# A change to a kernel

A Trainium2 kernel in Tile for eight cores. Each change is traced through the code before it is run; then its result is given, and at the end why.

## The inputs

From the reference program:

~~~python
kernel_name = 'mk_adaln_ffn_d1_seqx_r4_4d2ea3'
~~~

The reference program's inputs, by name, type and shape, before any split over the cores:

~~~text
x: bfloat16 [8, 256, 512]
cond_2048: bfloat16 [8, 512]
L0_cond_W_emb: bfloat16 [512, 1024]
L0_cond_b_emb: bfloat16 [1024]
L0_cond_g_norm: bfloat16 [512]
L0_cond_W_qkv: bfloat16 [512, 1536]
L0_cond_g_q: bfloat16 [32]
L0_cond_g_k: bfloat16 [32]
L0_cond_W_out: bfloat16 [512, 512]
L0_ffn_w1: bfloat16 [1408, 512]
L0_ffn_w2: bfloat16 [512, 1408]
L0_ffn_w3: bfloat16 [1408, 512]
~~~

## The kernel

This version passes the check below.

~~~python
from concourse import mybir
from concourse.kernels.custom_comms.operand import get_peer_info
from concourse.libnrt import ArmIdentity
BF16 = mybir.dt.bfloat16
F16 = mybir.dt.float16
F32 = mybir.dt.float32
ALU = mybir.AluOpType
ACT = mybir.ActivationFunctionType
AX = mybir.AxisListType
ENG = mybir.EngineType
CORES = ("core_a", "core_b", "hbm")
GROUPS = [list(range(8))]
MAGIC = 1536.0
NW = 1408 * 512
PIECES = [(0, slice(0, 512)), (1, slice(0, 256)), (1, slice(256, 512))]
def input_shard_spec():
    return {
        "x": (CORES, None, None),
        "cond_2048": (CORES, None),
        "L0_ffn_w1": (CORES, None),
        "L0_ffn_w2": (CORES, None),
        "L0_ffn_w3": (CORES, None),
    }
def kernel(tc, ins, outs):
    nc = tc.nc
    x_d, cond_d = ins["x"], ins["cond_2048"]
    wemb_d, bemb_d, gn_d = ins["L0_cond_W_emb"], ins["L0_cond_b_emb"], ins["L0_cond_g_norm"]
    wqkv_d, gq_d, gk_d, wout_d = ins["L0_cond_W_qkv"], ins["L0_cond_g_q"], ins["L0_cond_g_k"], ins["L0_cond_W_out"]
    w1_d, w2_d, w3_d = ins["L0_ffn_w1"], ins["L0_ffn_w2"], ins["L0_ffn_w3"]
    out = outs[0]
    logical_pa = {a.logical: a.pa for a in (ArmIdentity(k, n=128) for k in range(128))}
    with tc.sbuf_pool(name="c", bufs=1) as cp, \
            tc.sbuf_pool(name="wk", bufs=2) as wk, \
            tc.psum_pool(name="pq", bufs=2) as pq, \
            tc.psum_pool(name="ps", bufs=2) as ps, \
            tc.psum_pool(name="pt", bufs=2) as pt, \
            tc.manual_schedule(engines={ENG.PE, ENG.Activation, ENG.DVE}):
        cvec = cp.tile([4, 128], BF16, name="cvec")
        nc.scalar.dma_start(out=cvec[:], in_=cond_d[0].rearrange("(a b) -> a b", b=128))
        x_sb = cp.tile([128, 2, 512], BF16, name="x_sb")
        nc.sync.dma_start(out=x_sb[:], in_=x_d[0].rearrange("(t p) d -> p t d", p=128))
        gvec = cp.tile([12, 128], BF16, name="gvec")
        nc.scalar.dma_start(out=gvec[0:4, :], in_=gn_d[:].rearrange("(a b) -> a b", b=128))
        nc.scalar.dma_start(out=gvec[4:12, :], in_=bemb_d[:].rearrange("(a b) -> a b", b=128))
        wemb = cp.tile([128, 4, 1024], BF16, name="wemb")
        we_r = wemb_d[:, :].rearrange("(b p) c -> p b c", p=128)
        for i in range(2):
            nc.sync.dma_start(out=wemb[:, :, i * 512:(i + 1) * 512], in_=we_r[:, :, i * 512:(i + 1) * 512])
        wqkv = cp.tile([128, 4, 1536], BF16, name="wqkv")
        wq_r = wqkv_d[:, :].rearrange("(b p) c -> p b c", p=128)
        def load_qk(h):
            for c in range(2):
                cs = slice(c * 512 + h * 256, c * 512 + h * 256 + 256)
                nc.sync.dma_start(out=wqkv[:, :, cs], in_=wq_r[:, :, cs])
        load_qk(0)
        w13s = cp.tile([88, 2, 2, 512], BF16, name="w13s")
        w2s = cp.tile([64, 1408], BF16, name="w2s")
        nc.sync.dma_start(out=w13s[:, 0], in_=w1_d[:, :].rearrange("(i p) d -> p i d", p=88))
        nc.sync.dma_start(out=w13s[:, 1], in_=w3_d[:, :].rearrange("(i p) d -> p i d", p=88))
        nc.sync.dma_start(out=w2s[:], in_=w2_d[:, :])
        load_qk(1)
        nc.sync.dma_start(out=wqkv[:, :, 1024:1536], in_=wq_r[:, :, 1024:1536])
        wout = cp.tile([128, 4, 512], BF16, name="wout")
        nc.sync.dma_start(out=wout[:], in_=wout_d[:, :].rearrange("(b p) c -> p b c", p=128))
        warm = cp.tile([128, 512], BF16, name="warm")
        nc.vector.memset(warm[:], 0.0)
        onesb = cp.tile([128, 128], BF16, name="onesb")
        nc.vector.memset(onesb[:], 1.0)
        ident = cp.tile([128, 128], BF16, name="ident")
        nc.gpsimd.affine_select(out=ident[:], in_=onesb[:], pattern=[[-1, 128]], compare_op=ALU.is_equal,
                                fill=0.0, base=0, channel_multiplier=1)
        qvec = cp.tile([2, 4, 32], BF16, name="qvec")
        nc.gpsimd.dma_start(out=qvec[0:1], in_=gq_d[None, None, :].broadcast_to([1, 4, 32]))
        nc.gpsimd.dma_start(out=qvec[1:2], in_=gk_d[None, None, :].broadcast_to([1, 4, 32]))
        ones = cp.tile([128, 128], F32, name="ones")
        nc.vector.memset(ones[:], 1.0)
        eps6 = cp.tile([128, 1], F32, name="eps6")
        nc.vector.memset(eps6[:], 1e-6)
        magic = cp.tile([128, 1], F32, name="magic")
        nc.vector.memset(magic[:], MAGIC)
        nmagic = cp.tile([128, 1], F32, name="nmagic")
        nc.vector.memset(nmagic[:], -MAGIC)
        ident16 = cp.tile([128, 128], F16, name="ident16")
        nc.gpsimd.tensor_copy(out=ident16[:], in_=ident[:])
        ind = cp.tile([128, 28], BF16, name="ind")
        nc.vector.memset(ind[:], 0.0)
        e4 = cp.tile([128, 4], BF16, name="e4")
        nc.vector.memset(e4[:], 1.0 / 32)
        e5 = cp.tile([128, 4], BF16, name="e5")
        nc.gpsimd.affine_select(out=e5[:], in_=e4[:], pattern=[[-32, 4]], compare_op=ALU.is_ge,
                                fill=0.0, base=0, channel_multiplier=1)
        nc.gpsimd.affine_select(out=ind[:, 12:16], in_=e5[:], pattern=[[32, 4]], compare_op=ALU.is_ge,
                                fill=0.0, base=31, channel_multiplier=-1)
        ones_big = cp.tile([16, 512], F16, name="ones_big")
        nc.vector.memset(ones_big[:], 1.0)
        bc = cp.tile([16, 4, 4, 32], F16, name="bc")
        nc.gpsimd.affine_select(out=bc[:].rearrange("p a b c -> p (a b) c"),
                                in_=ones_big[:].rearrange("p (a c) -> p a c", c=32),
                                pattern=[[-1, 16], [0, 32]],
                                compare_op=ALU.is_equal, fill=0.0, base=0, channel_multiplier=1)
        sums = cp.tile([128, 4], F32, name="sums")
        nc.vector.memset(sums[:], 0.0)
        v_sb = cp.tile([128, 2, 16, 33], BF16, name="v_sb")
        nc.gpsimd.memset(v_sb[:, :, :, 32:33], 1.0)
        nc.scalar.preload_act_table_set("natural_log_exp_and_others")
        def keep_warm(n, pool=None, tag="s"):
            w_ps = (pool or ps).tile([128, 512], F32, name="w_ps", tag=tag)
            for _ in range(n):
                nc.tensor.matmul(w_ps[:], lhsT=warm[:, 0:128], rhs=warm[:], start=True, stop=True)
        keep_warm(8)
        ssq = cp.tile([128, 2], F32, name="ssq")
        xr = cp.tile([128, 2, 512], BF16, name="xr")
        xrs = cp.tile([128, 2], F32, name="xrs")
        xln = cp.tile([128, 2], F32, name="xln")
        for t in range(2):
            junk = wk.tile([128, 512], BF16, name="junk", tag="junk")
            nc.scalar.activation(out=junk[:], in_=x_sb[:, t, :], func=ACT.Square, accum_out=ssq[:, t:t + 1])
        nc.scalar.activation(out=xln[:], in_=ssq[:], func=ACT.Ln, scale=1.0 / 512, bias=eps6[:])
        nc.scalar.activation(out=xrs[:], in_=xln[:], func=ACT.Exp, scale=-0.5)
        c_ps = pt.tile([128, 4], BF16, name="c_ps", tag="t")
        nc.tensor.transpose(c_ps[:], cvec[:], ident[0:4, 0:4])
        keep_warm(4)
        cond_b = cp.tile([128, 4], BF16, name="cond_b")
        nc.vector.tensor_copy(out=cond_b[:], in_=c_ps[:])
        xTa_ps = pt.tile([128, 3, 2, 128], BF16, name="xTa_ps", tag="t")
        xTb_ps = pt.tile([128, 2, 128], BF16, name="xTb_ps", tag="t")
        xT_ps = [xTa_ps[:, 0], xTa_ps[:, 1], xTa_ps[:, 2], xTb_ps[:]]
        xnT = cp.tile([128, 4, 256], BF16, name="xnT")
        for t in range(2):
            nc.vector.tensor_scalar(out=xr[:, t, :], in0=x_sb[:, t, :], scalar1=xrs[:, t:t + 1], scalar2=None,
                                    op0=ALU.mult)
            for b in range(4):
                nc.tensor.transpose(xT_ps[b][:, t, :], xr[:, t, b * 128:(b + 1) * 128], ident[:])
        ss_ps = pq.tile([128, 8], F32, name="ss_ps", tag="q")
        for c in range(8):
            for b in range(4):
                nc.tensor.matmul(ss_ps[:, c:c + 1], lhsT=wemb[:, b, c * 128:(c + 1) * 128],
                                 rhs=cond_b[:, b:b + 1], start=b == 0, stop=b == 3)
        g_ps = pq.tile([128, 12], BF16, name="g_ps", tag="q")
        nc.tensor.transpose(g_ps[:], gvec[:], ident[0:12, 0:12])
        gb = cp.tile([128, 12], F32, name="gb")
        nc.vector.tensor_copy(out=gb[:], in_=g_ps[:])
        ss = cp.tile([128, 8], F32, name="ss")
        nc.vector.tensor_tensor(out=ss[:], in0=ss_ps[:], in1=gb[:, 4:12], op=ALU.add)
        a_sc = cp.tile([128, 4], F32, name="a_sc")
        nc.vector.scalar_tensor_tensor(out=a_sc[:], in0=ss[:, 0:4], scalar=1.0, in1=gb[:, 0:4],
                                       op0=ALU.add, op1=ALU.mult)
        keep_warm(5)
        for b in range(3):
            nc.vector.tensor_scalar(out=xnT[:, b, :], in0=xT_ps[b].rearrange("p t c -> p (t c)"),
                                    scalar1=a_sc[:, b:b + 1], scalar2=ss[:, 4 + b:5 + b],
                                    op0=ALU.mult, op1=ALU.add)
        nc.scalar.activation(out=xnT[:, 3, :], in_=xT_ps[3].rearrange("p t c -> p (t c)"), func=ACT.Identity,
                             scale=a_sc[:, 3:4], bias=ss[:, 7:8])
        def abs_sum(eng, src, col):
            p, n = src.shape
            if eng is nc.scalar:
                junk2 = wk.tile([128, 1024], BF16, name="junk2", tag="junk2")
                nc.scalar.activation(out=junk2[0:p, 0:n], in_=src, func=ACT.Abs, accum_out=sums[0:p, col:col + 1])
            else:
                nc.vector.tensor_reduce(out=sums[0:p, col:col + 1], in_=src, axis=AX.X, op=ALU.add,
                                        apply_absolute_value=True)
        qk_ps, qk_sb, qkn_sb, rms, rstds, pTs, sq_sb, bc_pss = {}, {}, {}, {}, {}, {}, {}, {}
        o_tok = cp.tile([128, 2, 512], BF16, name="o_tok")
        oT = cp.tile([128, 4, 256], BF16, name="oT")
        def proj(g, h):
            if h == 0:
                qk_ps[g] = pq.tile([128, 512], F32, name="qk_ps", tag="q")
            for b in range(4):
                nc.tensor.matmul(qk_ps[g][:, h * 256:(h + 1) * 256],
                                 lhsT=wqkv[:, b, h * 512 + g * 128:h * 512 + (g + 1) * 128],
                                 rhs=xnT[:, b, :], start=b == 0, stop=b == 3)
        def evac(g, eng):
            qk_sb[g] = cp.tile([128, 512], BF16, name=f"qk_sb{g}")
            if eng is nc.scalar:
                nc.scalar.copy(out=qk_sb[g][:], in_=qk_ps[g][:])
            else:
                nc.vector.tensor_copy(out=qk_sb[g][:], in_=qk_ps[g][:])
        def squares(g, eng):
            sq_sb[g] = wk.tile([128, 512], BF16, name="sq", tag="sq")
            eng.tensor_tensor(out=sq_sb[g][:], in0=qk_sb[g][:], in1=qk_sb[g][:], op=ALU.mult)
        def sumsq(g):
            gg = g % 2
            if gg == 0:
                rms[g // 2] = pt.tile([16, 256], F32, name="rms_ps", tag="t")
            for h in range(2):
                o = 12 - 4 * (2 * h + gg)
                nc.tensor.matmul(rms[g // 2][:], lhsT=ind[:, o:o + 16], rhs=sq_sb[g][:, h * 256:(h + 1) * 256],
                                 start=(gg == 0 and h == 0), stop=(gg == 1 and h == 1))
        def rstd_of(half):
            rln = wk.tile([16, 256], F32, name="rln", tag="rln")
            nc.scalar.activation(out=rln[:], in_=rms[half][:], func=ACT.Ln, bias=eps6[0:16, :])
            rstd = cp.tile([16, 256], F16, name=f"rstd{half}")
            nc.scalar.activation(out=rstd[:], in_=rln[:], func=ACT.Exp, scale=-0.5)
            rstds[half] = rstd
        def vproj(t):
            v_ps2 = pq.tile([128, 512], F32, name="v_ps2", tag="q")
            for b in range(4):
                nc.tensor.matmul(v_ps2[:], lhsT=xnT[:, b, t * 128:(t + 1) * 128], rhs=wqkv[:, b, 1024:1536],
                                 start=b == 0, stop=b == 3)
            nc.vector.tensor_copy(out=v_sb[:, t, :, 0:32], in_=v_ps2[:].rearrange("p (h d) -> p h d", d=32))
        def spread(g):
            bc_ps = pq.tile([128, 512], F32, name="bc_ps", tag="q")
            bc_pss[g] = bc_ps
            for h in range(2):
                nc.tensor.matmul(bc_ps[:, h * 256:(h + 1) * 256],
                                 lhsT=bc[:, 2 * h + g % 2].rearrange("p a b -> p (a b)"), rhs=rstds[g // 2][:],
                                 start=True, stop=True)
        def qknorm(g):
            bc_ps = bc_pss[g]
            qkn = cp.tile([128, 512], BF16, name=f"qkn{g}")
            qkn_sb[g] = qkn
            nc.vector.scalar_tensor_tensor(out=qkn[:, 0:256], in0=qk_sb[g][:, 0:256], scalar=gqk[:, 0:1],
                                           in1=bc_ps[:, 0:256], op0=ALU.mult, op1=ALU.mult)
            nc.vector.tensor_tensor(out=qkn[:, 256:512], in0=qk_sb[g][:, 256:512], in1=bc_ps[:, 256:512],
                                    op=ALU.mult)
        def scores(g, pr):
            qkn = qkn_sb[g]
            s_ps = ps.tile([128, 2, 512], F32, name="s_ps", tag="s")
            for kt in range(2):
                for i in range(2):
                    r = 32 * (2 * pr + i)
                    nc.tensor.matmul(s_ps[:, i, kt * 256:(kt + 1) * 256],
                                     lhsT=qkn[r:r + 32, 256 + kt * 128:256 + (kt + 1) * 128],
                                     rhs=qkn[r:r + 32, 0:256], start=True, stop=True)
            pT = wk.tile([128, 2, 512], BF16, name="pT", tag="pT", bufs=4)
            nc.scalar.activation(out=pT[:], in_=s_ps[:], func=ACT.Exp)
            pTs[g, pr] = pT
        o_pss = {}
        def pv(g, pr):
            if pr == 0:
                o_pss[g] = pt.tile([128, 2, 4, 33], F32, name="o_ps", tag="t")
            o_ps = o_pss[g]
            for j in (2 * pr, 2 * pr + 1):
                pT = pTs[g, j // 2]
                for t in range(2):
                    for kt in range(2):
                        nc.tensor.matmul(o_ps[:, t, j, :],
                                         lhsT=pT[:, j % 2, kt * 256 + t * 128:kt * 256 + (t + 1) * 128],
                                         rhs=v_sb[:, kt, 4 * g + j, :], start=kt == 0, stop=kt == 1)
        def normalise(g):
            o_ps = o_pss[g]
            rc = wk.tile([128, 2, 4, 1], F32, name="rc", tag="rc")
            nc.vector.reciprocal(out=rc[:], in_=o_ps[:, :, :, 32:33])
            for t in range(2):
                nc.vector.tensor_tensor(
                    out=o_tok[:, t, g * 128:(g + 1) * 128].rearrange("p (j d) -> p j d", d=32),
                    in0=o_ps[:, t, :, 0:32], in1=rc[:, t].broadcast_to([128, 4, 32]), op=ALU.mult)
        def flip(g):
            oT_ps = pt.tile([128, 256], BF16, name="oT_ps", tag="t")
            for t in range(2):
                nc.tensor.transpose(oT_ps[:, t * 128:(t + 1) * 128], o_tok[:, t, g * 128:(g + 1) * 128], ident[:])
            nc.vector.tensor_copy(out=oT[:, g, :], in_=oT_ps[:])
        pay13 = [cp.tile([128, 2, 4, 88], BF16, name=f"pay13{i}") for i in range(2)]
        pay2 = cp.tile([128, 11, 64], BF16, name="pay2")
        wall13 = [cp.tile([128, 8, 2, 4, 88], BF16, name=f"wall13{i}") for i in range(2)]
        wall2 = cp.tile([128, 8, 11, 64], BF16, name="wall2")
        mean = cp.tile([128, 4], F32, name="mean")
        nmean = cp.tile([128, 4], F32, name="nmean")
        rmean = cp.tile([128, 4], F32, name="rmean")
        mine = cp.tile([128, 4], F32, name="mine")
        every = cp.tile([128, 8, 4], F32, name="every")
        wqs = {}
        def send_sums():
            tot_ps = pt.tile([128, 4], F32, name="tot_ps", tag="t")
            nc.tensor.matmul(tot_ps[:], lhsT=ones[:], rhs=sums[:], start=True, stop=True)
            nc.vector.tensor_copy(out=mine[:, 0:3], in_=tot_ps[:, 0:3])
            nc.vector.tensor_tensor(out=mine[:, 3:4], in0=tot_ps[:, 3:4], in1=mine[:, 2:3], op=ALU.add)
            with tc.collective(replica_groups=GROUPS, shared_outs=[every[:]], sems=1) as cc:
                inc = cc.remote_dma_broadcast_einops(every[:], mine[:], remote_sem=cc.sems[0],
                                                     repeat="R p f -> S p R f")
                cc.wait_inc(cc.sems[0], inc, acquire=[every[:]])
        def means():
            nc.vector.tensor_reduce(out=mean[:], in_=every[:].rearrange("p r f -> p f r"), axis=AX.X, op=ALU.add)
            nc.vector.tensor_scalar(out=mean[:], in0=mean[:], scalar1=1.0 / NW, scalar2=1e-5, op0=ALU.mult,
                                    op1=ALU.max)
            nc.vector.tensor_scalar(out=nmean[:], in0=mean[:], scalar1=-1.0, scalar2=None, op0=ALU.mult)
            nc.vector.reciprocal(out=rmean[:], in_=mean[:])
        def wquant13(i):
            wcl = wk.tile([88, 2, 512], BF16, name="wcl", tag="wcl")
            wq = wk.tile([88, 2, 512], F16, name="wq", tag="wq")
            for w in range(2):
                nc.vector.tensor_scalar(out=wcl[:, w], in0=w13s[:, w, i], scalar1=mean[0:88, w:w + 1],
                                        scalar2=nmean[0:88, w:w + 1], op0=ALU.min, op1=ALU.max)
                nc.gpsimd.tensor_scalar(out=wq[:, w], in0=wcl[:, w], scalar1=rmean[0:88, w:w + 1],
                                        scalar2=MAGIC, op0=ALU.mult, op1=ALU.add)
            wqs[i] = wq
        def wflip13(i, eng):
            wt_ps = pt.tile([128, 2, 4, 88], F16, name="wt_ps", tag="t")
            for w in range(2):
                for b in range(4):
                    nc.tensor.transpose(wt_ps[:, w, b, :], wqs[i][:, w, b * 128:(b + 1) * 128], ident16[0:88, 0:88])
            dst, src = (z[:].rearrange("p w b c -> p (w b c)") for z in (pay13[i], wt_ps))
            if eng is nc.scalar:
                nc.scalar.activation(out=dst, in_=src, func=ACT.Identity, bias=nmagic[:])
            else:
                nc.vector.tensor_scalar(out=dst, in0=src, scalar1=MAGIC, scalar2=None, op0=ALU.subtract)
        def wquant2():
            wcl2 = cp.tile([64, 1408], BF16, name="wcl2")
            wq2 = cp.tile([64, 2, 8, 88], F16, name="wq2")
            nc.vector.tensor_scalar(out=wcl2[:], in0=w2s[:], scalar1=mean[0:64, 3:4], scalar2=nmean[0:64, 3:4],
                                    op0=ALU.min, op1=ALU.max)
            for i in range(2):
                nc.gpsimd.tensor_scalar(out=wq2[:, i], in0=wcl2[:].rearrange("p (r i c) -> p i r c", i=2, c=88)[:, i],
                                        scalar1=rmean[0:64, 3:4], scalar2=MAGIC, op0=ALU.mult, op1=ALU.add)
            wqs[2] = wq2
        def wflip2():
            wt_ps = pt.tile([128, 11, 64], F16, name="wt2_ps", tag="t")
            src = wqs[2][:].rearrange("p i r c -> p (i r c)")
            for j in range(11):
                nc.tensor.transpose(wt_ps[:, j, :], src[:, j * 128:(j + 1) * 128], ident16[0:64, 0:64])
            nc.scalar.activation(out=pay2[:].rearrange("p j c -> p (j c)"),
                                 in_=wt_ps[:].rearrange("p j c -> p (j c)"), func=ACT.Identity, bias=nmagic[:])
        def send_weights():
            with tc.collective(replica_groups=GROUPS, shared_outs=[w[:] for w in (*wall13, wall2)], sems=3) as cc:
                incs = []
                for k, (dst, src) in enumerate(zip((*wall13, wall2), (*pay13, pay2))):
                    d = dst[:].rearrange("p r j c -> p r (j c)") if k == 2 else dst[:].rearrange("p r w b c -> p r (w b c)")
                    s = src[:].rearrange("p j c -> p (j c)") if k == 2 else src[:].rearrange("p w b c -> p (w b c)")
                    incs.append(cc.remote_dma_broadcast_einops(d, s, remote_sem=cc.sems[k],
                                                               repeat="R p f -> S p R f"))
                for k, dst in enumerate((*wall13, wall2)):
                    cc.wait_inc(cc.sems[k], incs[k], acquire=[dst[:]])
        abs_sum(nc.scalar, w13s[:, 0].rearrange("p i d -> p (i d)"), 0)
        abs_sum(nc.vector, w13s[:, 1].rearrange("p i d -> p (i d)"), 1)
        proj(0, 0)
        proj(0, 1)
        evac(0, nc.scalar)
        squares(0, nc.vector)
        proj(1, 0)
        proj(1, 1)
        evac(1, nc.scalar)
        abs_sum(nc.vector, w2s[:, 0:704], 2)
        squares(1, nc.vector)
        abs_sum(nc.scalar, w2s[:, 704:1408], 3)
        sumsq(0)
        proj(2, 0)
        proj(2, 1)
        sumsq(1)
        rstd_of(0)
        evac(2, nc.vector)
        squares(2, nc.gpsimd)
        q_ps = pt.tile([128, 2], BF16, name="q_ps", tag="t")
        nc.tensor.transpose(q_ps[:], qvec[:].rearrange("p a b -> p (a b)"), ident[0:2, 0:2])
        gq_b = cp.tile([128, 2], F32, name="gq_b")
        nc.vector.tensor_copy(out=gq_b[:], in_=q_ps[:])
        gqk = cp.tile([128, 1], F32, name="gqk")
        nc.vector.scalar_tensor_tensor(out=gqk[:], in0=gq_b[:, 0:1], scalar=32 ** -0.5, in1=gq_b[:, 1:2],
                                       op0=ALU.mult, op1=ALU.mult)
        send_sums()
        proj(3, 0)
        proj(3, 1)
        evac(3, nc.scalar)
        squares(3, nc.gpsimd)
        spread(0)
        qknorm(0)
        spread(1)
        scores(0, 0)
        qknorm(1)
        scores(0, 1)
        sumsq(2)
        vproj(0)
        means()
        scores(1, 0)
        sumsq(3)
        rstd_of(1)
        vproj(1)
        wquant13(0)
        scores(1, 1)
        spread(2)
        qknorm(2)
        pv(0, 0)
        pv(0, 1)
        scores(2, 0)
        spread(3)
        qknorm(3)
        normalise(0)
        wflip13(0, nc.scalar)
        wquant13(1)
        scores(2, 1)
        flip(0)
        pv(1, 0)
        pv(1, 1)
        keep_warm(1, pq, "q")
        scores(3, 0)
        normalise(1)
        wflip13(1, nc.vector)
        keep_warm(1, pq, "q")
        scores(3, 1)
        wquant2()
        flip(1)
        pv(2, 0)
        pv(2, 1)
        keep_warm(2, pq, "q")
        normalise(2)
        flip(2)
        pv(3, 0)
        keep_warm(3, pq, "q")
        pv(3, 1)
        wflip2()
        send_weights()
        keep_warm(2, pq, "q")
        normalise(3)
        flip(3)
        fins = [cp.tile([128, cs.stop - cs.start], BF16, name=f"fin{k}") for k, (_, cs) in enumerate(PIECES)]
        st = [dict(), dict()]
        def outproj(t):
            tk = slice(t * 128, (t + 1) * 128)
            y_ps = pq.tile([128, 512], F32, name="y_ps", tag="q")
            for g in range(4):
                nc.tensor.matmul(y_ps[:], lhsT=oT[:, g, tk], rhs=wout[:, g, :], start=g == 0, stop=g == 3)
                if g == 0:
                    for g2 in range(3):
                        nc.tensor.matmul(y_ps[:, g2 * 128:(g2 + 1) * 128], lhsT=oT[:, g2, tk], rhs=ident[:],
                                         start=False, stop=False, skip_group_check=True)
                if g == 2:
                    nc.tensor.matmul(y_ps[:, 384:512], lhsT=oT[:, 3, tk], rhs=ident[:],
                                     start=False, stop=False, skip_group_check=True)
            st[t].update(y=y_ps)
        def yquant(t):
            y_ps = st[t]["y"]
            am = wk.tile([128, 1], F32, name="am", tag="am")
            nc.vector.tensor_reduce(out=am[:], in_=y_ps[:], axis=AX.X, op=ALU.max, apply_absolute_value=True)
            dq = wk.tile([128, 1], F32, name="dq", tag="dq")
            nc.vector.tensor_scalar(out=dq[:], in0=am[:], scalar1=1e-5, scalar2=1.0 / 127, op0=ALU.max, op1=ALU.mult)
            sc = wk.tile([128, 1], F32, name="sc", tag="sc")
            nc.vector.reciprocal(out=sc[:], in_=dq[:])
            yq = wk.tile([128, 512], F16, name="yq", tag="yq")
            nc.scalar.activation(out=yq[:], in_=y_ps[:], func=ACT.Identity, scale=sc[:], bias=magic[:])
            c13 = wk.tile([128, 2], F32, name="c13", tag="c13")
            nc.vector.tensor_scalar(out=c13[:], in0=mean[:, 0:2], scalar1=dq[:], scalar2=None, op0=ALU.mult)
            st[t].update(c13=c13, yq=yq)
        def yflip(t):
            yq = st[t]["yq"]
            yT_ps = pt.tile([128, 4, 128], F16, name="yT_ps", tag="t")
            for b in range(4):
                nc.tensor.transpose(yT_ps[:, b, :], yq[:, b * 128:(b + 1) * 128], ident16[:])
            xq = wk.tile([128, 4, 128], BF16, name="xq", tag="xq")
            nc.vector.tensor_scalar(out=xq[:], in0=yT_ps[:], scalar1=MAGIC, scalar2=127.0,
                                    op0=ALU.subtract, op1=ALU.min)
            hh = wk.tile([128, 1408], F32, name="hh", tag="hh")
            hm = wk.tile([128, 4], F32, name="hm", tag="hm")
            st[t].update(xq=xq, hh=hh, hm=hm)
        def up(t, c):
            s = st[t]
            c13, xq, hh, hm = s["c13"], s["xq"], s["hh"], s["hm"]
            rs = slice(4 * (c % 2), 4 * (c % 2) + 4)
            h_ps = ps.tile([128, 2, 512], F32, name="h_ps", tag="s")
            for w in range(2):
                for b in range(4):
                    nc.tensor.matmul(h_ps[:, w, 0:352].rearrange("p (r c) -> p r c", r=4), lhsT=xq[:, b, :],
                                     rhs=wall13[c // 2][:, rs, w, b, :], start=b == 0, stop=b == 3)
            sg = wk.tile([128, 352], F32, name="sg", tag="sg")
            nc.scalar.activation(out=sg[:], in_=h_ps[:, 0, 0:352], func=ACT.Silu, scale=c13[:, 0:1])
            cs = slice(c * 352, (c + 1) * 352)
            nc.vector.tensor_tensor(out=hh[:, cs], in0=h_ps[:, 1, 0:352], in1=sg[:], op=ALU.mult)
            nc.vector.tensor_reduce(out=hm[:, c:c + 1], in_=hh[:, cs], axis=AX.X, op=ALU.max,
                                    apply_absolute_value=True)
        def hquant(t, split):
            s = st[t]
            c13, hh, hm = s["c13"], s["hh"], s["hm"]
            ha = wk.tile([128, 1], F32, name="ha", tag="ha")
            nc.vector.tensor_reduce(out=ha[:], in_=hm[:], axis=AX.X, op=ALU.max)
            hs = wk.tile([128, 1], F32, name="hs", tag="hs")
            nc.vector.tensor_scalar(out=hs[:], in0=ha[:], scalar1=c13[:, 1:2], scalar2=1e-5, op0=ALU.mult, op1=ALU.max)
            hr = wk.tile([128, 1], F32, name="hr", tag="hr")
            nc.vector.reciprocal(out=hr[:], in_=hs[:])
            hf = wk.tile([128, 1], F32, name="hf", tag="hf")
            nc.vector.tensor_scalar(out=hf[:], in0=hr[:], scalar1=127.0, scalar2=c13[:, 1:2], op0=ALU.mult, op1=ALU.mult)
            hq = wk.tile([128, 1408], F16, name="hq", tag="hq")
            nc.scalar.activation(out=hq[:, split:1408], in_=hh[:, split:1408], func=ACT.Identity, scale=hf[:],
                                 bias=magic[:])
            if split:
                nc.vector.tensor_scalar(out=hq[:, 0:split], in0=hh[:, 0:split], scalar1=hf[:], scalar2=MAGIC,
                                        op0=ALU.mult, op1=ALU.add)
            ho = wk.tile([128, 1], F32, name="ho", tag="ho")
            nc.vector.tensor_scalar(out=ho[:], in0=hs[:], scalar1=1.0 / 127, scalar2=mean[:, 3:4],
                                    op0=ALU.mult, op1=ALU.mult)
            hT = wk.tile([128, 11, 128], BF16, name="hT", tag="hT")
            s.update(hq=hq, ho=ho, hT=hT)
        def hflip(t, lo, hi):
            hq, hT = st[t]["hq"], st[t]["hT"]
            hT_ps = pt.tile([128, 4, 128], F16, name="hT_ps", tag="t")
            for j in range(lo, hi):
                nc.tensor.transpose(hT_ps[:, j - lo, :], hq[:, j * 128:(j + 1) * 128], ident16[:])
            nc.vector.tensor_scalar(out=hT[:, lo:hi, :], in0=hT_ps[:, 0:hi - lo, :], scalar1=MAGIC,
                                    scalar2=127.0, op0=ALU.subtract, op1=ALU.min)
        def down(t, lo, hi, cs=slice(0, 512)):
            if lo == 0:
                st[t]["o2", cs.start] = pq.tile([128, 512], F32, name="o2_ps", tag="q")
            rs = slice(cs.start // 64, cs.stop // 64)
            for j in range(lo, hi):
                nc.tensor.matmul(st[t]["o2", cs.start][:, cs].rearrange("p (r c) -> p r c", c=64),
                                 lhsT=st[t]["hT"][:, j, :], rhs=wall2[:, rs, j, :], start=j == 0, stop=j == 10)
        def finish(k):
            t, cs = PIECES[k]
            nc.vector.scalar_tensor_tensor(out=fins[k][:], in0=st[t]["o2", cs.start][:, cs], scalar=st[t]["ho"][:],
                                           in1=x_sb[:, t, cs], op0=ALU.mult, op1=ALU.add)
        outproj(0)
        yquant(0)
        outproj(1)
        keep_warm(4)
        yflip(0)
        yquant(1)
        up(0, 0)
        yflip(1)
        up(0, 1)
        up(0, 2)
        up(0, 3)
        up(1, 0)
        hquant(0, 704)
        up(1, 1)
        up(1, 2)
        hflip(0, 0, 4)
        hflip(0, 4, 8)
        up(1, 3)
        hflip(0, 8, 11)
        down(0, 0, 11)
        hquant(1, 896)
        finish(0)
        hflip(1, 0, 4)
        hflip(1, 4, 8)
        down(1, 0, 4, PIECES[1][1])
        hflip(1, 8, 11)
        down(1, 4, 11, PIECES[1][1])
        finish(1)
        down(1, 0, 11, PIECES[2][1])
        finish(2)
        gats = [cp.tile([128, 8, cs.stop - cs.start], BF16, name=f"gat{k}") for k, (_, cs) in enumerate(PIECES)]
        with tc.collective(replica_groups=GROUPS, shared_outs=[g[:] for g in gats], sems=len(PIECES)) as cc:
            for arm in tc.SwitchCoreId([ENG.Pool, ENG.SP], n=128):
                rank = arm.logical % 8
                base = arm.logical - rank
                root = logical_pa[base]
                if rank == 0:
                    cc.wait_entry_barrier(synchronizes=[g[:] for g in gats])
                for k, (t, cs) in enumerate(PIECES):
                    if rank:
                        peer = get_peer_info(arm.pa, root)
                        cc.remote_dma(gats[k][:, rank, :], fins[k][:], remote_sem=cc.sems[k], pid=peer.peer_pid,
                                      routing_id=peer.peer_routing_id, dma_engine_mask=peer.peer_dma_mask)
                    else:
                        ot = out[:, t * 128:(t + 1) * 128, cs].rearrange("r p d -> p r d")
                        nc.sync.dma_start(out=ot[:, 0, :], in_=fins[k][:])
                        inc = sum(get_peer_info(logical_pa[base + r], root).peer_dma_mask.bit_count()
                                  for r in range(1, 8))
                        cc.wait_inc(cc.sems[k], inc, acquire=[gats[k][:]])
                        nc.sync.dma_start(out=ot[:, 1:8, :], in_=gats[k][:, 1:8, :])
~~~

## The check

Each version is built for the chip and then run in the instruction-level simulator with its race detector on. The run must end, and the outputs must be finite and agree with the reference within bounds. A version can fail by a data race, a semaphore race, a deadlock, NaN or inf, wrong values, a read of memory that it has not written, or a refusal by the build. The simulator fills memory that was never written with NaN and refuses most reads of bytes that still belong to an earlier tile. Tile gives a tile its slot at its first write; tiles of one tag take their slots in the order in which the code first writes them, while other ready work may be reordered; a deadlock over slots is found when the kernel is built. The race detector takes semaphore waits and drains, with what follows from them, as order. Queue order serves between TensorE's matmuls and transposes, except in the row-tile case below; on another engine it does not order a compute instruction's write after an earlier compute instruction's read, whatever the distance. It also counts as data races, when nothing orders them, two engines on one PSUM bank and 32-partition quadrant, reads included; two matmuls from different row tiles of one tiling mode into one bank and quadrant; and two Pool instructions in which different Q7 cores both read or both write the same 16 partitions, the cores being counted from each operand's start partition. A wait on an engine's compute instruction covers its earlier compute instructions. Most reads of SBUF or PSUM bytes last written under another tensor's name are refused, padding included.

## Change 1, to the kernel above

~~~diff
--- before.py
+++ after.py
@@ -1,3 +1,4 @@
+from contextlib import ExitStack
 from concourse import mybir
 from concourse.kernels.custom_comms.operand import get_peer_info
 from concourse.libnrt import ArmIdentity
@@ -12,7 +13,7 @@
 GROUPS = [list(range(8))]
 MAGIC = 1536.0
 NW = 1408 * 512
-PIECES = [(0, slice(0, 512)), (1, slice(0, 256)), (1, slice(256, 512))]
+PIECES = [(0, slice(0, 256)), (0, slice(256, 512)), (1, slice(0, 256)), (1, slice(256, 512))]
 def input_shard_spec():
     return {
         "x": (CORES, None, None),
@@ -29,7 +30,7 @@
     w1_d, w2_d, w3_d = ins["L0_ffn_w1"], ins["L0_ffn_w2"], ins["L0_ffn_w3"]
     out = outs[0]
     logical_pa = {a.logical: a.pa for a in (ArmIdentity(k, n=128) for k in range(128))}
-    with tc.sbuf_pool(name="c", bufs=1) as cp, \
+    with ExitStack() as stack, tc.sbuf_pool(name="c", bufs=1) as cp, \
             tc.sbuf_pool(name="wk", bufs=2) as wk, \
             tc.psum_pool(name="pq", bufs=2) as pq, \
             tc.psum_pool(name="ps", bufs=2) as ps, \
@@ -52,11 +53,11 @@
             for c in range(2):
                 cs = slice(c * 512 + h * 256, c * 512 + h * 256 + 256)
                 nc.sync.dma_start(out=wqkv[:, :, cs], in_=wq_r[:, :, cs])
-        load_qk(0)
         w13s = cp.tile([88, 2, 2, 512], BF16, name="w13s")
         w2s = cp.tile([64, 1408], BF16, name="w2s")
         nc.sync.dma_start(out=w13s[:, 0], in_=w1_d[:, :].rearrange("(i p) d -> p i d", p=88))
         nc.sync.dma_start(out=w13s[:, 1], in_=w3_d[:, :].rearrange("(i p) d -> p i d", p=88))
+        load_qk(0)
         nc.sync.dma_start(out=w2s[:], in_=w2_d[:, :])
         load_qk(1)
         nc.sync.dma_start(out=wqkv[:, :, 1024:1536], in_=wq_r[:, :, 1024:1536])
@@ -145,6 +146,8 @@
         a_sc = cp.tile([128, 4], F32, name="a_sc")
         nc.vector.scalar_tensor_tensor(out=a_sc[:], in0=ss[:, 0:4], scalar=1.0, in1=gb[:, 0:4],
                                        op0=ALU.add, op1=ALU.mult)
+        q_ps = pq.tile([128, 2], BF16, name="q_ps", tag="q")
+        nc.tensor.transpose(q_ps[:], qvec[:].rearrange("p a b -> p (a b)"), ident[0:2, 0:2])
         keep_warm(5)
         for b in range(3):
             nc.vector.tensor_scalar(out=xnT[:, b, :], in0=xT_ps[b].rearrange("p t c -> p (t c)"),
@@ -152,6 +155,11 @@
                                     op0=ALU.mult, op1=ALU.add)
         nc.scalar.activation(out=xnT[:, 3, :], in_=xT_ps[3].rearrange("p t c -> p (t c)"), func=ACT.Identity,
                              scale=a_sc[:, 3:4], bias=ss[:, 7:8])
+        gq_b = cp.tile([128, 2], F32, name="gq_b")
+        nc.vector.tensor_copy(out=gq_b[:], in_=q_ps[:])
+        gqk = cp.tile([128, 1], F32, name="gqk")
+        nc.vector.scalar_tensor_tensor(out=gqk[:], in0=gq_b[:, 0:1], scalar=32 ** -0.5, in1=gq_b[:, 1:2],
+                                       op0=ALU.mult, op1=ALU.mult)
         def abs_sum(eng, src, col):
             p, n = src.shape
             if eng is nc.scalar:
@@ -193,12 +201,14 @@
             rstd = cp.tile([16, 256], F16, name=f"rstd{half}")
             nc.scalar.activation(out=rstd[:], in_=rln[:], func=ACT.Exp, scale=-0.5)
             rstds[half] = rstd
+        v_pss = {}
         def vproj(t):
-            v_ps2 = pq.tile([128, 512], F32, name="v_ps2", tag="q")
+            v_pss[t] = pq.tile([128, 512], F32, name="v_ps2", tag="q")
             for b in range(4):
-                nc.tensor.matmul(v_ps2[:], lhsT=xnT[:, b, t * 128:(t + 1) * 128], rhs=wqkv[:, b, 1024:1536],
+                nc.tensor.matmul(v_pss[t][:], lhsT=xnT[:, b, t * 128:(t + 1) * 128], rhs=wqkv[:, b, 1024:1536],
                                  start=b == 0, stop=b == 3)
-            nc.vector.tensor_copy(out=v_sb[:, t, :, 0:32], in_=v_ps2[:].rearrange("p (h d) -> p h d", d=32))
+        def vevac(t):
+            nc.vector.tensor_copy(out=v_sb[:, t, :, 0:32], in_=v_pss[t][:].rearrange("p (h d) -> p h d", d=32))
         def spread(g):
             bc_ps = pq.tile([128, 512], F32, name="bc_ps", tag="q")
             bc_pss[g] = bc_ps
@@ -216,41 +226,57 @@
                                     op=ALU.mult)
         def scores(g, pr):
             qkn = qkn_sb[g]
-            s_ps = ps.tile([128, 2, 512], F32, name="s_ps", tag="s")
+            s_ps = ps.tile([128, 2, 2, 256], F32, name="s_ps", tag="s")
             for kt in range(2):
                 for i in range(2):
                     r = 32 * (2 * pr + i)
-                    nc.tensor.matmul(s_ps[:, i, kt * 256:(kt + 1) * 256],
-                                     lhsT=qkn[r:r + 32, 256 + kt * 128:256 + (kt + 1) * 128],
+                    nc.tensor.matmul(s_ps[:, i, kt, :], lhsT=qkn[r:r + 32, 256 + kt * 128:256 + (kt + 1) * 128],
                                      rhs=qkn[r:r + 32, 0:256], start=True, stop=True)
-            pT = wk.tile([128, 2, 512], BF16, name="pT", tag="pT", bufs=4)
-            nc.scalar.activation(out=pT[:], in_=s_ps[:], func=ACT.Exp)
-            pTs[g, pr] = pT
-        o_pss = {}
-        def pv(g, pr):
-            if pr == 0:
-                o_pss[g] = pt.tile([128, 2, 4, 33], F32, name="o_ps", tag="t")
-            o_ps = o_pss[g]
-            for j in (2 * pr, 2 * pr + 1):
-                pT = pTs[g, j // 2]
-                for t in range(2):
-                    for kt in range(2):
-                        nc.tensor.matmul(o_ps[:, t, j, :],
-                                         lhsT=pT[:, j % 2, kt * 256 + t * 128:kt * 256 + (t + 1) * 128],
-                                         rhs=v_sb[:, kt, 4 * g + j, :], start=kt == 0, stop=kt == 1)
-        def normalise(g):
-            o_ps = o_pss[g]
-            rc = wk.tile([128, 2, 4, 1], F32, name="rc", tag="rc")
-            nc.vector.reciprocal(out=rc[:], in_=o_ps[:, :, :, 32:33])
-            for t in range(2):
-                nc.vector.tensor_tensor(
-                    out=o_tok[:, t, g * 128:(g + 1) * 128].rearrange("p (j d) -> p j d", d=32),
-                    in0=o_ps[:, t, :, 0:32], in1=rc[:, t].broadcast_to([128, 4, 32]), op=ALU.mult)
-        def flip(g):
-            oT_ps = pt.tile([128, 256], BF16, name="oT_ps", tag="t")
-            for t in range(2):
-                nc.tensor.transpose(oT_ps[:, t * 128:(t + 1) * 128], o_tok[:, t, g * 128:(g + 1) * 128], ident[:])
-            nc.vector.tensor_copy(out=oT[:, g, :], in_=oT_ps[:])
+            pT = wk.tile([128, 2, 2, 256], BF16, name="pT", tag="pT", bufs=4)
+            nc.scalar.activation(out=pT[:].rearrange("p i k q -> p (i k q)"),
+                                 in_=s_ps[:].rearrange("p i k q -> p (i k q)"), func=ACT.Exp)
+            for i in range(2):
+                for kt in range(2):
+                    for t in range(2):
+                        pTs[g, 2 * pr + i, kt, t] = pT[:, i, kt, t * 128:(t + 1) * 128]
+        def scores2(pr, t):
+            s_ps = ps.tile([128, 2, 2, 2, 128], F32, name="s_ps", tag="s")
+            for gg in range(2):
+                qkn = qkn_sb[2 + gg]
+                for kt in range(2):
+                    for i in range(2):
+                        r = 32 * (2 * pr + i)
+                        nc.tensor.matmul(s_ps[:, i, gg, kt, :],
+                                         lhsT=qkn[r:r + 32, 256 + kt * 128:256 + (kt + 1) * 128],
+                                         rhs=qkn[r:r + 32, t * 128:(t + 1) * 128], start=True, stop=True)
+            pT = wk.tile([128, 2, 2, 2, 128], BF16, name="pT2", tag="pT2", bufs=4)
+            nc.scalar.activation(out=pT[:].rearrange("p i g k q -> p (i g k q)"),
+                                 in_=s_ps[:].rearrange("p i g k q -> p (i g k q)"), func=ACT.Exp)
+            for i in range(2):
+                for kt in range(2):
+                    for gg in range(2):
+                        pTs[2 + gg, 2 * pr + i, kt, t] = pT[:, i, gg, kt, :]
+        o_pss, oT_pss = {}, {}
+        def pv(g, t, js=(0, 1, 2, 3)):
+            if js[0] == 0:
+                o_pss[g, t] = pt.tile([128, 4, 33], F32, name="o_ps", tag="t")
+            o_ps = o_pss[g, t]
+            for j in js:
+                for kt in range(2):
+                    nc.tensor.matmul(o_ps[:, j, :], lhsT=pTs[g, j, kt, t], rhs=v_sb[:, kt, 4 * g + j, :],
+                                     start=kt == 0, stop=kt == 1)
+        def normalise(g, t):
+            o_ps = o_pss[g, t]
+            rc = wk.tile([128, 4, 1], F32, name="rc", tag="rc")
+            nc.vector.reciprocal(out=rc[:], in_=o_ps[:, :, 32:33])
+            nc.vector.tensor_tensor(
+                out=o_tok[:, t, g * 128:(g + 1) * 128].rearrange("p (j d) -> p j d", d=32),
+                in0=o_ps[:, :, 0:32], in1=rc[:].broadcast_to([128, 4, 32]), op=ALU.mult)
+        def flip(t, gs):
+            oT_ps = pt.tile([128, 2, 128], BF16, name="oT_ps", tag="t")
+            for k, g in enumerate(gs):
+                nc.tensor.transpose(oT_ps[:, k, :], o_tok[:, t, g * 128:(g + 1) * 128], ident[:])
+            nc.vector.tensor_copy(out=oT[:, gs[0]:gs[-1] + 1, t * 128:(t + 1) * 128], in_=oT_ps[:, 0:len(gs), :])
         pay13 = [cp.tile([128, 2, 4, 88], BF16, name=f"pay13{i}") for i in range(2)]
         pay2 = cp.tile([128, 11, 64], BF16, name="pay2")
         wall13 = [cp.tile([128, 8, 2, 4, 88], BF16, name=f"wall13{i}") for i in range(2)]
@@ -282,7 +308,8 @@
             for w in range(2):
                 nc.vector.tensor_scalar(out=wcl[:, w], in0=w13s[:, w, i], scalar1=mean[0:88, w:w + 1],
                                         scalar2=nmean[0:88, w:w + 1], op0=ALU.min, op1=ALU.max)
-                nc.gpsimd.tensor_scalar(out=wq[:, w], in0=wcl[:, w], scalar1=rmean[0:88, w:w + 1],
+                eng = nc.vector if (i, w) == (0, 0) else nc.gpsimd
+                eng.tensor_scalar(out=wq[:, w], in0=wcl[:, w], scalar1=rmean[0:88, w:w + 1],
                                         scalar2=MAGIC, op0=ALU.mult, op1=ALU.add)
             wqs[i] = wq
         def wflip13(i, eng):
@@ -309,114 +336,30 @@
             src = wqs[2][:].rearrange("p i r c -> p (i r c)")
             for j in range(11):
                 nc.tensor.transpose(wt_ps[:, j, :], src[:, j * 128:(j + 1) * 128], ident16[0:64, 0:64])
-            nc.scalar.activation(out=pay2[:].rearrange("p j c -> p (j c)"),
-                                 in_=wt_ps[:].rearrange("p j c -> p (j c)"), func=ACT.Identity, bias=nmagic[:])
-        def send_weights():
-            with tc.collective(replica_groups=GROUPS, shared_outs=[w[:] for w in (*wall13, wall2)], sems=3) as cc:
-                incs = []
-                for k, (dst, src) in enumerate(zip((*wall13, wall2), (*pay13, pay2))):
-                    d = dst[:].rearrange("p r j c -> p r (j c)") if k == 2 else dst[:].rearrange("p r w b c -> p r (w b c)")
-                    s = src[:].rearrange("p j c -> p (j c)") if k == 2 else src[:].rearrange("p w b c -> p (w b c)")
-                    incs.append(cc.remote_dma_broadcast_einops(d, s, remote_sem=cc.sems[k],
-                                                               repeat="R p f -> S p R f"))
-                for k, dst in enumerate((*wall13, wall2)):
-                    cc.wait_inc(cc.sems[k], incs[k], acquire=[dst[:]])
-        abs_sum(nc.scalar, w13s[:, 0].rearrange("p i d -> p (i d)"), 0)
-        abs_sum(nc.vector, w13s[:, 1].rearrange("p i d -> p (i d)"), 1)
-        proj(0, 0)
-        proj(0, 1)
-        evac(0, nc.scalar)
-        squares(0, nc.vector)
-        proj(1, 0)
-        proj(1, 1)
-        evac(1, nc.scalar)
-        abs_sum(nc.vector, w2s[:, 0:704], 2)
-        squares(1, nc.vector)
-        abs_sum(nc.scalar, w2s[:, 704:1408], 3)
-        sumsq(0)
-        proj(2, 0)
-        proj(2, 1)
-        sumsq(1)
-        rstd_of(0)
-        evac(2, nc.vector)
-        squares(2, nc.gpsimd)
-        q_ps = pt.tile([128, 2], BF16, name="q_ps", tag="t")
-        nc.tensor.transpose(q_ps[:], qvec[:].rearrange("p a b -> p (a b)"), ident[0:2, 0:2])
-        gq_b = cp.tile([128, 2], F32, name="gq_b")
-        nc.vector.tensor_copy(out=gq_b[:], in_=q_ps[:])
-        gqk = cp.tile([128, 1], F32, name="gqk")
-        nc.vector.scalar_tensor_tensor(out=gqk[:], in0=gq_b[:, 0:1], scalar=32 ** -0.5, in1=gq_b[:, 1:2],
-                                       op0=ALU.mult, op1=ALU.mult)
-        send_sums()
-        proj(3, 0)
-        proj(3, 1)
-        evac(3, nc.scalar)
-        squares(3, nc.gpsimd)
-        spread(0)
-        qknorm(0)
-        spread(1)
-        scores(0, 0)
-        qknorm(1)
-        scores(0, 1)
-        sumsq(2)
-        vproj(0)
-        means()
-        scores(1, 0)
-        sumsq(3)
-        rstd_of(1)
-        vproj(1)
-        wquant13(0)
-        scores(1, 1)
-        spread(2)
-        qknorm(2)
-        pv(0, 0)
-        pv(0, 1)
-        scores(2, 0)
-        spread(3)
-        qknorm(3)
-        normalise(0)
-        wflip13(0, nc.scalar)
-        wquant13(1)
-        scores(2, 1)
-        flip(0)
-        pv(1, 0)
-        pv(1, 1)
-        keep_warm(1, pq, "q")
-        scores(3, 0)
-        normalise(1)
-        wflip13(1, nc.vector)
-        keep_warm(1, pq, "q")
-        scores(3, 1)
-        wquant2()
-        flip(1)
-        pv(2, 0)
-        pv(2, 1)
-        keep_warm(2, pq, "q")
-        normalise(2)
-        flip(2)
-        pv(3, 0)
-        keep_warm(3, pq, "q")
-        pv(3, 1)
-        wflip2()
-        send_weights()
-        keep_warm(2, pq, "q")
-        normalise(3)
-        flip(3)
+            nc.vector.tensor_scalar(out=pay2[:].rearrange("p j c -> p (j c)"),
+                                    in0=wt_ps[:].rearrange("p j c -> p (j c)"), scalar1=MAGIC, scalar2=None,
+                                    op0=ALU.subtract)
+        walls = (*wall13, wall2)
+        def send_weight(cc, k):
+            dst, src = walls[k], (*pay13, pay2)[k]
+            pat = "p r j c -> p r (j c)" if k == 2 else "p r w b c -> p r (w b c)"
+            inc = cc.remote_dma_broadcast_einops(dst[:].rearrange(pat), src[:].rearrange(pat.replace(" r", "")),
+                                                 remote_sem=cc.sems[k], repeat="R p f -> S p R f")
+            cc.wait_inc(cc.sems[k], inc, acquire=[dst[:]])
         fins = [cp.tile([128, cs.stop - cs.start], BF16, name=f"fin{k}") for k, (_, cs) in enumerate(PIECES)]
         st = [dict(), dict()]
-        def outproj(t):
+        def outproj(t, g):
             tk = slice(t * 128, (t + 1) * 128)
-            y_ps = pq.tile([128, 512], F32, name="y_ps", tag="q")
-            for g in range(4):
-                nc.tensor.matmul(y_ps[:], lhsT=oT[:, g, tk], rhs=wout[:, g, :], start=g == 0, stop=g == 3)
-                if g == 0:
-                    for g2 in range(3):
-                        nc.tensor.matmul(y_ps[:, g2 * 128:(g2 + 1) * 128], lhsT=oT[:, g2, tk], rhs=ident[:],
-                                         start=False, stop=False, skip_group_check=True)
-                if g == 2:
-                    nc.tensor.matmul(y_ps[:, 384:512], lhsT=oT[:, 3, tk], rhs=ident[:],
-                                     start=False, stop=False, skip_group_check=True)
-            st[t].update(y=y_ps)
+            if g == 0:
+                st[t]["y"] = pq.tile([128, 512], F32, name="y_ps", tag="q")
+            y_ps = st[t]["y"]
+            if g == 3:
+                nc.tensor.matmul(y_ps[:, 384:512], lhsT=oT[:, 3, tk], rhs=ident[:], start=False, stop=False,
+                                 skip_group_check=True)
+            nc.tensor.matmul(y_ps[:], lhsT=oT[:, g, tk], rhs=wout[:, g, :], start=g == 0, stop=g == 3)
+            if g < 3:
+                nc.tensor.matmul(y_ps[:, g * 128:(g + 1) * 128], lhsT=oT[:, g, tk], rhs=ident[:],
+                                 start=False, stop=False, skip_group_check=True)
         def yquant(t):
             y_ps = st[t]["y"]
             am = wk.tile([128, 1], F32, name="am", tag="am")
@@ -426,7 +369,11 @@
             sc = wk.tile([128, 1], F32, name="sc", tag="sc")
             nc.vector.reciprocal(out=sc[:], in_=dq[:])
             yq = wk.tile([128, 512], F16, name="yq", tag="yq")
-            nc.scalar.activation(out=yq[:], in_=y_ps[:], func=ACT.Identity, scale=sc[:], bias=magic[:])
+            if t == 0:
+                nc.vector.tensor_scalar(out=yq[:], in0=y_ps[:], scalar1=sc[:], scalar2=MAGIC, op0=ALU.mult,
+                                        op1=ALU.add)
+            else:
+                nc.scalar.activation(out=yq[:], in_=y_ps[:], func=ACT.Identity, scale=sc[:], bias=magic[:])
             c13 = wk.tile([128, 2], F32, name="c13", tag="c13")
             nc.vector.tensor_scalar(out=c13[:], in0=mean[:, 0:2], scalar1=dq[:], scalar2=None, op0=ALU.mult)
             st[t].update(c13=c13, yq=yq)
@@ -496,17 +443,103 @@
             t, cs = PIECES[k]
             nc.vector.scalar_tensor_tensor(out=fins[k][:], in0=st[t]["o2", cs.start][:, cs], scalar=st[t]["ho"][:],
                                            in1=x_sb[:, t, cs], op0=ALU.mult, op1=ALU.add)
-        outproj(0)
+        abs_sum(nc.scalar, w13s[:, 0].rearrange("p i d -> p (i d)"), 0)
+        abs_sum(nc.vector, w13s[:, 1].rearrange("p i d -> p (i d)"), 1)
+        proj(0, 0)
+        proj(0, 1)
+        evac(0, nc.scalar)
+        squares(0, nc.vector)
+        abs_sum(nc.scalar, w2s[:, 704:1408], 3)
+        proj(1, 0)
+        proj(1, 1)
+        evac(1, nc.scalar)
+        abs_sum(nc.vector, w2s[:, 0:704], 2)
+        squares(1, nc.vector)
+        sumsq(0)
+        proj(2, 0)
+        proj(2, 1)
+        send_sums()
+        sumsq(1)
+        rstd_of(0)
+        evac(2, nc.vector)
+        squares(2, nc.gpsimd)
+        proj(3, 0)
+        proj(3, 1)
+        evac(3, nc.scalar)
+        squares(3, nc.gpsimd)
+        spread(0)
+        qknorm(0)
+        scores(0, 0)
+        scores(0, 1)
+        spread(1)
+        vproj(0)
+        qknorm(1)
+        cc = stack.enter_context(tc.collective(replica_groups=GROUPS, shared_outs=[w[:] for w in walls], sems=3))
+        means()
+        wquant13(0)
+        sumsq(2)
+        vproj(1)
+        sumsq(3)
+        rstd_of(1)
+        vevac(0)
+        scores(1, 0)
+        vevac(1)
+        spread(2)
+        qknorm(2)
+        scores(1, 1)
+        spread(3)
+        qknorm(3)
+        wflip13(0, nc.vector)
+        send_weight(cc, 0)
+        pv(0, 0)
+        normalise(0, 0)
+        scores2(0, 0)
+        wquant13(1)
+        pv(1, 0)
+        normalise(1, 0)
+        scores2(1, 0)
+        flip(0, (0, 1))
+        outproj(0, 0)
+        outproj(0, 1)
+        wflip13(1, nc.vector)
+        send_weight(cc, 1)
+        scores2(0, 1)
+        pv(2, 0)
+        normalise(2, 0)
+        pv(3, 0)
+        normalise(3, 0)
+        flip(0, (2, 3))
+        outproj(0, 2)
+        outproj(0, 3)
+        scores2(1, 1)
+        nc.scalar.preload_act_table_set("silu_and_others")
         yquant(0)
-        outproj(1)
-        keep_warm(4)
+        wquant2()
+        pv(0, 1)
+        normalise(0, 1)
+        keep_warm(2)
         yflip(0)
+        up(0, 0)
+        pv(1, 1)
+        normalise(1, 1)
+        flip(1, (0, 1))
+        pv(2, 1)
+        normalise(2, 1)
+        pv(3, 1)
+        normalise(3, 1)
+        wflip2()
+        send_weight(cc, 2)
+        stack.close()
+        outproj(1, 0)
+        outproj(1, 1)
+        up(0, 1)
+        flip(1, (2, 3))
+        outproj(1, 2)
+        outproj(1, 3)
+        up(0, 2)
         yquant(1)
-        up(0, 0)
+        up(0, 3)
         yflip(1)
-        up(0, 1)
-        up(0, 2)
-        up(0, 3)
         up(1, 0)
         hquant(0, 704)
         up(1, 1)
@@ -515,17 +548,19 @@
         hflip(0, 4, 8)
         up(1, 3)
         hflip(0, 8, 11)
-        down(0, 0, 11)
+        down(0, 0, 11, PIECES[0][1])
         hquant(1, 896)
         finish(0)
+        down(0, 0, 11, PIECES[1][1])
         hflip(1, 0, 4)
         hflip(1, 4, 8)
-        down(1, 0, 4, PIECES[1][1])
+        finish(1)
+        down(1, 0, 4, PIECES[2][1])
         hflip(1, 8, 11)
-        down(1, 4, 11, PIECES[1][1])
-        finish(1)
-        down(1, 0, 11, PIECES[2][1])
+        down(1, 4, 11, PIECES[2][1])
         finish(2)
+        down(1, 0, 11, PIECES[3][1])
+        finish(3)
         gats = [cp.tile([128, 8, cs.stop - cs.start], BF16, name=f"gat{k}") for k, (_, cs) in enumerate(PIECES)]
         with tc.collective(replica_groups=GROUPS, shared_outs=[g[:] for g in gats], sems=len(PIECES)) as cc:
             for arm in tc.SwitchCoreId([ENG.Pool, ENG.SP], n=128):
~~~

### Trace

1. Hunks in order.
- `ExitStack` is imported and entered first in the `with`.
- `PIECES` becomes four 256-wide pieces.
- `load_qk(0)` moves behind the w1/w3 loads.
- `q_ps` moves from tag "t" to tag "q"; `gq_b` and `gqk` move earlier.
- `vproj` is split into `vproj` and `vevac`.
- `scores` is reshaped, `scores2(pr, t)` is added with tag `pT2`, and `pv`, `normalise` and `flip` work per token half.
- `wquant13` puts (0,0) on VectorE, and `pay2` is evacuated by VectorE.
- `send_weights` becomes `send_weight(cc, k)`.
- `outproj` goes per `g`, and `yquant(0)` uses VectorE.
- The schedule is reordered, with one collective opened early and closed by `stack.close()`.

2. Names and shapes. `gqk` is assigned before any `qknorm` call. `st`, `fins`, `walls` and `v_pss` exist before their calls. `pat.replace(" r", "")` turns "p r j c -> p r (j c)" into "p j c -> p (j c)", and the five-axis form into "p w b c -> p (w b c)"; both fit `pay2` and `pay13`. No undefined name is found.

3. Do the new score tiles mix row tiles in a bank? In `scores2`, `s_ps[:, i, gg, kt, :]` has 2·2·128 = 512 fp32 per `i`, so `i` selects the 2 KiB bank. With pr=0, bank 0 gets only r=0 and bank 1 only r=32; with pr=1, 64 and 96. In `scores`, `i` also spans 512 fp32. Consecutive score tiles in a slot have an `Exp` read between them. The row-tile collision that the Trainium skill's PSUM page describes does not arise. Each start=True group is one matmul, so clearing the bank's bits loses nothing.

4. Are probabilities indexed correctly? In `scores`, j=2pr+i, and the `t` slice of the last axis gives queries t·128 onward. In `scores2`, rhs is `qkn[r:r + 32, t * 128:(t + 1) * 128]`, and `pT[:, i, gg, kt, :]` is stored under (2+gg, 2pr+i, kt, t). `pv` uses keys kt against `v_sb[:, kt, 4 * g + j, :]`. All match. Tag `pT` gets four tiles with bufs=4, and `pT2` gets four with four, so neither rotates.

5. Can tag "q" (two slots) deadlock? First writes: ss, g, q_ps, qk0..qk3, bc0, bc1, v0, v1, bc2, bc3, y0, y1, then four o2.
- q_ps needs g or ss free: both are read before the transpose in code.
- qk1 needs q_ps: `gq_b` precedes it.
- bc1 needs qk3: `evac(3)` on ScalarE precedes.
- v0 needs bc0: `qknorm(0)`. v1 needs bc1: `qknorm(1)`, written before `vproj(1)`.
- bc2 needs v0: `vevac(0)` is before `spread(2)` in code. VectorE reaches it only after `means()`, which waits for the sums exchange; that exchange needs only work ahead of it on every core.
- bc3 needs v1: `vevac(1)` precedes `qknorm(2)`.
- y0 needs bc2 and y1 needs bc3: both norms are earlier.
- The first o2 needs y0, the second y1; the third needs `finish(0)`, the fourth `finish(1)`. All are written earlier.
No cycle.

6. Tag "t": c, xTa, xTb, rms0, tot, rms1, wt0, o00, o10, oT, wt1, o20, o30, oT, o01, yT0, o11, oT, o21, o31, wt2, oT, yT1, hT.
- tot is written while rms0 is open, in another slot; xTb has been read into `xnT` by then.
- o00 needs rms1: `rstd_of(1)` precedes.
- Middle: wt1 needs o10, and `normalise(1, 0)` precedes it; o30 needs wt1, and VectorE evacuates it in `wflip13(1, nc.vector)`.
- oT for `flip(1, (0, 1))` needs yT0, read in `yflip(0)`.
- Last: yT1 needs wt2, read by the new VectorE subtract.
Every release stands ahead of the next claim. Tag "s" alternates in the same way; `keep_warm(2)` takes the slot of `scores2(0, 1)` after its `Exp`.

7. Does the split `outproj` keep its sums? g=0 starts with all 512 columns. The identity adds on 0:128, 128:256 and 256:384 follow with start=False; at g=3 the 384:512 add comes before the stop matmul. Matmuls placed between, such as `scores2(1, 1)`'s predecessors, go to other banks, so no other `first_mm` clears y's bits. `flip(t, gs)` fills `oT[:, 0:2]` and then `oT[:, 2:4]` for the half before each read. The sum is the same.

8. Weight collective. `cc` opens after `send_sums` has closed its own. Each `send_weight` does a broadcast, then `cc.wait_inc(cc.sems[k], inc, acquire=[dst[:]])`. Could waits now interleaved with sends lock the cores? Wait 0 needs only every core's send 0, which has no wait of this collective before it except entry readiness. Send 1 needs `wquant13(1)` on Pool, which may sit behind wait 0; peers have already sent 0. Send 2 needs `wflip2` on TensorE, behind `up(0, 0)`, which needs only wall 0. Three separate semaphores keep the increments apart.

9. `up(0, 0)` reads `wall13[0]` while the collective is still open. Is the read ordered? The `acquire` on that wall precedes it, and the final collective likewise reads `gats` within its block after `wait_inc`. `up(0, 2)` uses `wall13[1]`, acquired by wait 1; `wall2` is acquired before `down`. The body of the builder's collective is not printed, so a rule against other work inside it cannot be excluded.

10. Operands. `yquant(0)` on VectorE reads one PSUM input, a [128,1] scalar and an immediate, and writes F16 to SBUF: legal. y·sc stays near ±127, so adding 1536 rounds to integers in F16 as before. The (0,0) `tensor_scalar` on VectorE is all SBUF, and its w=1 partner on Pool writes another half of `wq`. The `pay2` subtract reads F16 PSUM at aligned addresses.

11. `preload_act_table_set("silu_and_others")` comes after the last `Exp` in ScalarE order; later functions are Silu and Identity. The ScalarE page says cheap functions appear in every set; it does not list this name, which leaves a small build risk.

12. Tail and space. `finish(0..3)` each follow their `down`. o2 keys (t, 0) and (t, 256) are distinct, and `rs` is 0:4 or 4:8. Gats total 4·4096 bytes, as before; growth is mainly 8 KiB for `pT2`, small.

13. Weighing: no fault was found. The riskiest new access is `up(0, 0)` reading `wall13[0]` inside the open collective, closed by the `acquire=[dst[:]]` wait in `send_weight`. The remaining doubts are the builder's handling of the long-lived collective and the table-set name. The forecast is that the version passes.

Verdict before the run: it passes the check (chance of passing: 80 in 100).

### Result

The version passed the check.

## Why change 1 passed

A near version deadlocked:

~~~text
concourse.bass_interp.DeadlockException: Deadlock detected!
Tile yT_ps_639 (needed by I-640, InstMatmult from kernel.py::363) is waiting for a slot of tag 't' of pool 'pt' (bufs=2); all of that tag's slots are held by o_ps_618, o_ps_627.
If the tiles on a line above must be live at the same time, raise bufs= for their tag or give some of them another tag.
Core 0, ins I-641, InstMatmult from kernel.py::363 deadlocked waiting for instruction I-640, InstMatmult from kernel.py::363 to start in instruction I-641
Core 0, ins I-642, InstMatmult from kernel.py::363 deadlocked waiting for instruction I-641, InstMatmult from kernel.py::363 to start in instruction I-642
[cut]
~~~

From that version to this one (the hunks that bear on the fault; 2 others are left out):

~~~diff
--- before.py
+++ after.py
@@ -457,51 +479,49 @@
         wquant13(0)
         sumsq(2)
-        scores(1, 0)
         vproj(1)
         sumsq(3)
+        rstd_of(1)
         vevac(0)
-        rstd_of(1)
+        scores(1, 0)
         vevac(1)
-        scores(0, 1)
         spread(2)
         qknorm(2)
+        scores(1, 1)
+        spread(3)
+        qknorm(3)
         wflip13(0, nc.vector)
         send_weight(cc, 0)
-        scores(2, 0)
-        spread(3)
-        qknorm(3)
         pv(0, 0)
         normalise(0, 0)
-        scores(3, 0)
+        scores2(0, 0)
         wquant13(1)
         pv(1, 0)
         normalise(1, 0)
+        scores2(1, 0)
         flip(0, (0, 1))
-        scores(1, 1)
+        outproj(0, 0)
+        outproj(0, 1)
+        wflip13(1, nc.vector)
+        send_weight(cc, 1)
+        scores2(0, 1)
         pv(2, 0)
         normalise(2, 0)
-        wflip13(1, nc.vector)
-        send_weight(cc, 1)
-        outproj(0, 0)
-        outproj(0, 1)
-        flip(0, (2,))
-        scores(2, 1)
-        outproj(0, 2)
         pv(3, 0)
         normalise(3, 0)
-        flip(0, (3,))
+        flip(0, (2, 3))
+        outproj(0, 2)
         outproj(0, 3)
-        scores(3, 1)
+        scores2(1, 1)
         nc.scalar.preload_act_table_set("silu_and_others")
         yquant(0)
         wquant2()
         pv(0, 1)
-        pv(1, 1)
+        normalise(0, 1)
         keep_warm(2)
         yflip(0)
-        normalise(0, 1)
+        up(0, 0)
+        pv(1, 1)
         normalise(1, 1)
         flip(1, (0, 1))
-        up(0, 0)
         pv(2, 1)
         normalise(2, 1)
~~~

The tightest place is pool `pt`, tag `t`, with two slots around `yflip(0)`. The order here is `pv(0, 1)`, `normalise(0, 1)`, `keep_warm(2)`, `yflip(0)`, `up(0, 0)`, `pv(1, 1)`. When `yT_ps` is first written, only the `o_ps` of (0, 1) precedes it since the `oT_ps` of `flip(0, (2, 3))`, whose VectorE copy stands earlier. `yT_ps` takes that slot, and `pv(1, 1)` then takes the one freed by `normalise(0, 1)`.

The near version wrote `pv(0, 1)`, `pv(1, 1)`, `keep_warm(2)`, `yflip(0)`, and only then `normalise(0, 1)`. Its message says `yT_ps_639` waits while `o_ps_618, o_ps_627` hold all slots; these are the tiles of (0, 1) and (1, 1), the last two of tag `t` written before `yT_ps`. Their readers are the two `normalise` calls on VectorE, which come after the `xq` evacuation in `yflip(0)`. That evacuation needs the `yT_ps` transposes, and `manual_schedule` names DVE, so VectorE keeps the written order: a cycle.

The deciding rule comes from the message and the check's text: a tile gets a slot at its first write, so a reader that frees a slot must not stand behind work needing that slot. Nothing of the near version reaches a chip.

The trace in hindsight. The forecast was right. Step 6 decided it: its list "o01, yT0, o11" is the right order, and its other two-back claims recount correctly. It closed this claim only by its general sentence, without quoting `normalise(0, 1)`, and step 13 ranked another access as riskiest.

Step 8 is false in "Pool, which may sit behind wait 0": by default `cc.wait_inc` executes nothing and holds no engine; this core's later accesses to the acquired wall wait, and `wquant13(1)` is not one of them. Its conclusion of no lock stands.

The pass settles step 9's doubt about work inside the open collective, which rested on unprinted builder code, and step 11's doubt about the name `silu_and_others`.

To carry over. When a reordering moves work among tiles of one two-slot PSUM tag under a manual schedule, check for each first write that the readers freeing the two slots do not both stand, on their engines, behind work that needs the new tile.
